# A change to a kernel

A Trainium2 kernel in raw Bass. Each change is traced through the code before it is run; then its result is given, and at the end why.

## The inputs

The reference program's inputs, by name, type and shape:

~~~text
x: float32 [16, 256, 256]
cond_1024: float32 [16, 256]
L0_cond_conv_b: float32 [256]
L0_cond_Wp: float32 [256, 128]
L0_cond_bp: float32 [128]
L0_cond_Ws: float32 [256, 64]
L0_cond_bs: float32 [64]
L0_cond_A_log: float32 [64]
L0_cond_dt_log: float32 [64]
L0_cond_Wo: float32 [64, 256]
L0_cond_bo: float32 [256]
L1_cond_Wx: float32 [256, 256]
L1_cond_Wh: float32 [256, 256]
L1_cond_b: float32 [256]
~~~

## The kernel

This version passes the check below.

~~~python
import concourse.bass as bass
from concourse import mybir
from contextlib import ExitStack
FP32 = mybir.dt.float32
BF16 = mybir.dt.bfloat16
ACT = mybir.ActivationFunctionType
ALU = mybir.AluOpType
SQUARE_SCALE = 0.5188665390014648
LOG1P = [(-0.042396362870931625, 0.8761447668075562), (-0.7386612892150879, 0.7267640233039856),
         (-1.2038626670837402, 0.11630015820264816), (0.5237411260604858, 0.29748833179473877)]
class Chunk:
    def __init__(self, lap, at):
        self.lap, self.at = lap, at
    def __add__(self, d):
        return Chunk(self.lap, self.at + d)
    def count(self, per_chunk, plus):
        v = per_chunk * self.at + plus
        return v if isinstance(self.lap, int) else self.lap * (4 * per_chunk) + v
    def laps(self, per_lap, plus=0):
        v = per_lap * (self.at // 4 + 1 + plus)
        return v if isinstance(self.lap, int) else self.lap * per_lap + v
    @property
    def slot(self):
        return self.at % 4
    @property
    def pair(self):
        return self.at % 2
def build(nc, x, cond, conv_b, Wp, bp, Ws, bs, A_log, dt_log, Wo, bo, Wx, Wh, b, out):
    B, L, D = x.shape
    N = Ws.shape[1]
    TAPS = B
    P = 128
    HALVES = D // P
    STEPS = 16
    COLS = STEPS * B
    CHUNKS = L // STEPS
    RING = 4
    HALO = (TAPS - 1) * B
    TILE_T = P // B
    TILES = COLS // P
    BH = B // 2
    POOL_TAPS = 8
    PE_TAPS = {1: (6, 4), 2: (3, 3)}
    FIRST_POOL_TAPS = {1: (4, 4), 2: (5, 5)}
    PRODUCT_BUFFERS = 4
    FIRST_LOOPED, LAPS = 1, 3
    assert CHUNKS == FIRST_LOOPED + RING * LAPS + 3 and 2 * N == P and TILES == 2 and HALVES == 2
    ctx = ExitStack()
    with ctx:
        def sb(name, shape, dt=FP32):
            return ctx.enter_context(nc.sbuf_tensor(name, shape, dt))
        def sem(name):
            return ctx.enter_context(nc.semaphore(name))
        most_diagonals = max(max(n) for n in PE_TAPS.values())
        Wp_sb = sb("Wp_sb", [P, HALVES, 2 * N])
        Ws_sb = sb("Ws_sb", [P, HALVES, N])
        Wx_sb = sb("Wx_sb", [P, HALVES, D])
        Wh_sb = sb("Wh_sb", [P, HALVES, D])
        diagonals = sb("diagonals", [P, HALVES, most_diagonals, P])
        Wo_bo = sb("Wo_bo", [N + 1, D])
        Wo_boT = sb("Wo_boT", [P, HALVES, N + 1])
        Wox = sb("Wox", [N + 1, D])
        b_row = sb("b_row", [N + 1, D])
        cond_rows = sb("cond_rows", [B + 1, D])
        bp_row = sb("bp_row", [1, 2 * N])
        n_rows = sb("n_rows", [3, N])
        columns = sb("columns", [P, HALVES * (TAPS + 1) + 4])
        taps = columns[:, 0:HALVES * (TAPS + 1)].rearrange("p (h k) -> p h k", h=HALVES)
        conv_bT = taps[:, :, TAPS]
        after = HALVES * (TAPS + 1)
        bp_col = columns[:, after:after + 1]
        bs_col = columns[:, after + 1:after + 2]
        logs = columns[:, after + 2:after + 4]
        warm = sb("warm", [P, len(LOG1P)])
        logs_abs = sb("logs_abs", [P, 2])
        logs_exp = sb("logs_exp", [P, 2])
        logs_squares = sb("logs_squares", [P, len(LOG1P), 2])
        logs_sp = sb("logs_sp", [P, 2])
        dt_A = sb("dt_A", [P, 1])
        decay = sb("decay", [P, 1])
        decays = sb("decays", [P, BH, STEPS])
        ident = sb("ident", [P, P])
        x_rows = sb("x_rows", [P, RING, TILES, D])
        x_again = sb("x_again", [P, RING, TILES, D])
        xT = sb("xT", [P, HALVES, HALO + RING * COLS])
        products = sb("products", [P, PRODUCT_BUFFERS, COLS])
        pool_conv = sb("pool_conv", [P, 2, HALVES, COLS])
        conv = sb("conv", [P, 2, HALVES, COLS])
        z_abs = sb("z_abs", [P, BH, STEPS])
        z_exp = sb("z_exp", [P, BH, STEPS])
        z_squares = sb("z_squares", [P, len(LOG1P), BH, STEPS])
        z_relu = sb("z_relu", [P, BH, STEPS])
        shifts = sb("shifts", [P, len(LOG1P)])
        u_sb = sb("u_sb", [P, BH, STEPS])
        c_tanh = sb("c_tanh", [P, BH, STEPS])
        drive = sb("drive", [P, BH, STEPS])
        state = sb("state", [P, 2, BH, STEPS])
        yT = sb("yT", [N + 1, RING, COLS])
        hT = sb("hT", [P, RING, HALVES, COLS])
        out_rows = sb("out_rows", [P, RING, D])
        BANK = 512
        psum = ctx.enter_context(nc.psum_tensor("psum", [P, 8 * BANK], FP32))
        rec_ps = [psum[:, 2 * q * BANK:2 * (q + 1) * BANK].rearrange("p (m n) -> p m n", m=HALVES)
                  for q in range(2)]
        xt_ps, proj_ps, *out_ps = [psum[:, q * BANK:(q + 1) * BANK] for q in range(4, 8)]
        w_in = {n: sem("in_" + n) for n in ("Wp", "Ws", "Wx", "Wh", "Wo", "bo", "b", "cond", "conv_b", "vectors")}
        rows_in = [sem(f"rows_in{r}") for r in range(RING)]
        again_in = [sem(f"again_in{r}") for r in range(RING)]
        cleared = sem("cleared")
        ident_ready = sem("ident_ready")
        taps_ps_ready = sem("taps_ps_ready")
        vectors_ps_ready = sem("vectors_ps_ready")
        vectors_ready = sem("vectors_ready")
        shifts_ready = sem("shifts_ready")
        diagonals_ready = sem("diagonals_ready")
        diagonal_sums = sem("diagonal_sums")
        taps_ready = sem("taps_ready")
        WoT_ps_ready = sem("WoT_ps_ready")
        WoT_ready = sem("WoT_ready")
        Wox_ps_ready = sem("Wox_ps_ready")
        Wox_copied = sem("Wox_copied")
        Wox_ready = sem("Wox_ready")
        consts = sem("consts")
        logs_act = sem("logs_act")
        xt_ps_ready = sem("xt_ps_ready")
        xt_ready = sem("xt_ready")
        halo_ready = sem("halo_ready")
        pool_step = sem("pool_step")
        product_ready = sem("product_ready")
        pool_base = [sem(f"pool_base{h}") for h in range(HALVES)]
        conv_step = [sem(f"conv_step{h}") for h in range(HALVES)]
        conv_ready = [sem(f"conv_ready{h}") for h in range(HALVES)]
        proj_ready = sem("proj_ready")
        abs_ready = sem("abs_ready")
        exp_ready = sem("exp_ready")
        squares_ready = sem("squares_ready")
        relu_ready = sem("relu_ready")
        u_ready = sem("u_ready")
        tanh_ready = sem("tanh_ready")
        tail_step = sem("tail_step")
        y_ready = sem("y_ready")
        mm_ready = sem("mm_ready")
        h_ready = sem("h_ready")
        out_ps_ready = sem("out_ps_ready")
        out_ready = sem("out_ready")
        stored = [sem(f"stored{r}") for r in range(RING)]
        block = ctx.enter_context(nc.Block())
        CLEARED = 4
        FIRST_AT = dict(project=3, transposes=0, evacuate=2, absolutes=5, exponential=6, squares={7: (0, 1), 8: (2, 3)},
                        relus=9, inputs=10, tanhs=11,
                        tail={7: (0,), 8: (1,), 9: (2,), 10: (3, 4), 11: (5, 6), 12: (7, 8), 13: (9,)})
        USUAL_AT = dict(project=0, transposes=4, evacuate=6, absolutes=2, exponential=3,
                        squares={4: (0,), 5: (1,), 6: (2,), 7: (3,)}, relus=8, inputs=9, tanhs=10,
                        tail={5: (0,), 6: (1,), 7: (2,), 8: (3,), 9: (4,), 10: (5,), 11: (6, 7), 12: (8, 9)})
        CARRIED = 7
        CHAIN = len(LOG1P) + 4
        def windows(eng, window):
            for w in range(FIRST_LOOPED):
                window(Chunk(0, w), w)
            with eng.Fori(0, LAPS) as lap:
                for w in range(RING):
                    window(Chunk(lap, FIRST_LOOPED + w), None)
            for w in range(CHUNKS - 3, CHUNKS):
                window(Chunk(0, w), w)
        PRODUCTS = HALVES * POOL_TAPS
        SUMS = HALVES * (POOL_TAPS - 1)
        FIRST_SUMS = sum(FIRST_POOL_TAPS[1]) + sum(FIRST_POOL_TAPS[2])
        def is_early(c):
            return isinstance(c.lap, int) and c.at in PE_TAPS
        def sums_before(c, h, k):
            if is_early(c):
                first = sum(FIRST_POOL_TAPS[1]) * (c.at - 1) + sum(FIRST_POOL_TAPS[c.at][:h]) + k - PE_TAPS[c.at][h]
                return lambda plus: first + plus
            return lambda plus: (c + -3).count(SUMS, FIRST_SUMS + h * (POOL_TAPS - 1) + k - 1 + plus)
        def product_slot(c, h, k):
            return sums_before(Chunk(0, c.at), h, k)(0) % PRODUCT_BUFFERS
        def dve_first(c, h):
            return PE_TAPS[c.at][h] + FIRST_POOL_TAPS[c.at][h] if is_early(c) else POOL_TAPS
        def dve_taps_before(c, h, k):
            steps = [TAPS - 1] + [TAPS - dve_first(Chunk(0, n), h) - 1 for n in PE_TAPS]
            if is_early(c):
                return sum(steps[:c.at]) + k - dve_first(c, h)
            return (c + -3).count(TAPS - POOL_TAPS - 1, sum(steps) + k - POOL_TAPS)
        def stores_before(c):
            v = 16 * (c.at // 2 + 1)
            return v if isinstance(c.lap, int) else c.lap * (16 * RING // 2) + v
        def exists(w, ahead):
            return w is None or 0 <= w + ahead < CHUNKS
        def rows_of(t, c, j):
            first = c.count(STEPS, TILE_T * j)
            return t[:, bass.ds(first, TILE_T), :].rearrange("b t d -> t b d")
        @block.sync
        def _(sp):
            def load(dst, c, done):
                for j in range(TILES):
                    sp.dma_start(dst[:, c.slot, j, :], rows_of(x, c, j)).then_inc(done[c.slot], 16)
            sp.dma_start(cond_rows[0:B, :], cond).then_inc(w_in["cond"], 16)
            load(x_rows, Chunk(0, 0), rows_in)
            load(x_rows, Chunk(0, 1), rows_in)
            sp.dma_start(Wh_sb[:, :, :], Wh.rearrange("(k p) n -> p k n", p=P)).then_inc(w_in["Wh"], 16)
            sp.dma_start(Ws_sb[:, :, :], Ws.rearrange("(k p) n -> p k n", p=P)).then_inc(w_in["Ws"], 16)
            sp.dma_start(Wo_bo[0:N, :], Wo).then_inc(w_in["Wo"], 16)
            sp.dma_start(Wx_sb[:, :, :], Wx.rearrange("(k p) n -> p k n", p=P)).then_inc(w_in["Wx"], 16)
            load(x_rows, Chunk(0, 2), rows_in)
            sp.dma_start(Wp_sb[:, :, :], Wp.rearrange("(k p) n -> p k n", p=P)).then_inc(w_in["Wp"], 16)
            def load_chunk(c):
                sp.wait_ge(xt_ps_ready, c.count(1, -RING + 1))
                load(x_rows, c, rows_in)
                sp.wait_ge(out_ready, c.count(TILES, -(RING - 1) * TILES))
                load(x_again, c, again_in)
            for n in range(RING):
                if n == RING - 1:
                    load(x_rows, Chunk(0, n), rows_in)
                load(x_again, Chunk(0, n), again_in)
            with sp.Fori(0, CHUNKS // RING - 1) as lap:
                for n in range(RING):
                    load_chunk(Chunk(lap, RING + n))
            for k in range(RING):
                sp.wait_ge(stored[k], 16 * (CHUNKS // 2 + 1))
        @block.gpsimd
        def _(pool):
            pool.memset(ident[:, :], 0.0).then_inc(ident_ready, 1)
            for i, (shift, _) in enumerate(LOG1P):
                pool.memset(shifts[:, i:i + 1], shift).then_inc(shifts_ready, 1)
            pool.wait_ge(ident_ready, 1)
            pool.affine_select(out=ident[:, :], in_=ident[:, :], compare_op=ALU.not_equal, fill=1.0,
                               base=0, pattern=[[-1, P]], channel_multiplier=1).then_inc(ident_ready, 1)
            pool.dma_start(bp_row[:, :], bp.rearrange("(o n) -> o n", o=1)).then_inc(w_in["vectors"], 16)
            for row, v in enumerate((bs, A_log, dt_log)):
                pool.dma_start(n_rows[row:row + 1, :], v.rearrange("(o n) -> o n", o=1)).then_inc(w_in["vectors"], 16)
            pool.dma_start(Wo_bo[N:N + 1, :], bo.rearrange("(o n) -> o n", o=1)).then_inc(w_in["bo"], 16)
            def add_taps(c, h, k, first=1):
                p = sums_before(c, h, k)
                pool.wait_ge(product_ready, p(1))
                if k > first:
                    pool.wait_ge(pool_step, p(0))
                else:
                    pool.wait_ge(pool_base[h], c.count(1, 0))
                acc = pool_conv[:, c.pair, h, :]
                ins = pool.tensor_tensor(acc, acc, products[:, product_slot(c, h, k), :], ALU.add)
                ins.then_inc(pool_step, 1)
            pool.wait_ge(taps_ready, 1)
            pool.wait_ge(ident_ready, 2)
            for h in range(HALVES):
                n = max(PE_TAPS[c][h] for c in PE_TAPS)
                pool.tensor_tensor(diagonals[:, h, 0:n, :], ident[:, :].unsqueeze(1).broadcast_to([P, n, P]),
                                   taps[:, h, 0:n].unsqueeze(2).broadcast_to([P, n, P]),
                                   ALU.mult).then_inc(diagonals_ready, 1)
            pool.dma_start(b_row[N:N + 1, :], b.rearrange("(o n) -> o n", o=1)).then_inc(w_in["b"], 16)
            for n in PE_TAPS:
                for h in range(HALVES):
                    for k in range(FIRST_POOL_TAPS[n][h]):
                        add_taps(Chunk(0, n), h, PE_TAPS[n][h] + k, PE_TAPS[n][h])
            def window(c, w):
                if exists(w, 3):
                    for h in range(HALVES):
                        for k in range(1, POOL_TAPS):
                            add_taps(c + 3, h, k)
            windows(pool, window)
        packed = [(0, slice(0, N)), (1, slice(N, P))]
        def unpacked(ap, half):
            return ap.rearrange("p (t b) -> p b t", b=B)[:, half * BH:(half + 1) * BH, :]
        @block.scalar
        def _(act):
            act.dma_start(cond_rows[B:B + 1, :], conv_b.rearrange("(o n) -> o n", o=1)).then_inc(w_in["conv_b"], 16)
            act.wait_ge(shifts_ready, len(LOG1P))
            nc.scalar.activation(warm[:, :], shifts[:, :], ACT.Exp)
            act.wait_ge(taps_ps_ready, 1)
            nc.scalar.activation(columns[:, 0:after], out_ps[0][:, 0:after], ACT.Copy).then_inc(taps_ready, 1)
            def store(c, j):
                k = 2 * c.pair + j
                act.wait_ge(out_ready, c.count(TILES, j + 1))
                act.dma_start(rows_of(out, c, j), out_rows[:, k, :]).then_inc(stored[k], 16)
            def evacuate(c, h):
                if h == 0:
                    act.wait_ge(xt_ps_ready, c.count(1, 1))
                first = HALO + COLS * c.slot
                nc.scalar.activation(xT[:, h, first:first + COLS], xt_ps[:, h * COLS:(h + 1) * COLS],
                                     ACT.Copy).then_inc(xt_ready, 1)
            def history(c, h):
                act.wait_ge(xt_ready, c.count(HALVES, h + 1))
                end = HALO + COLS * RING
                nc.scalar.activation(xT[:, h, 0:HALO], xT[:, h, end - HALO:end], ACT.Copy).then_inc(halo_ready, 1)
            def from_diagonals(n, h):
                act.wait_ge(diagonal_sums, (n - 1) * HALVES + h + 1)
                nc.scalar.activation(pool_conv[:, n % 2, h, :], rec_ps[1][:, h, (n - 1) * COLS:n * COLS], ACT.Identity,
                                     bias=conv_bT[:, h:h + 1]).then_inc(pool_base[h], 1)
            def multiply(c, h, k):
                at = HALO + COLS * c.slot + (k - TAPS + 1) * B
                src = xT[:, h, at:at + COLS]
                weight = taps[:, h, k:k + 1]
                if k == 0:
                    act.wait_ge(xt_ready, c.count(HALVES, h + 1))
                    if c.slot == 0 and c.at >= RING:
                        act.wait_ge(halo_ready, c.laps(HALVES, -1))
                    act.wait_ge(conv_ready[h], c.count(1, -1))
                    nc.scalar.activation(pool_conv[:, c.pair, h, :], src, ACT.Identity, scale=weight,
                                         bias=conv_bT[:, h:h + 1]).then_inc(pool_base[h], 1)
                    return
                if is_early(c) and k == PE_TAPS[c.at][h]:
                    act.wait_ge(xt_ready, c.count(HALVES, h + 1))
                if not (c.at == 1 and is_early(c) and sums_before(c, h, k)(0) < PRODUCT_BUFFERS):
                    act.wait_ge(pool_step, sums_before(c, h, k)(1 - PRODUCT_BUFFERS))
                nc.scalar.activation(products[:, product_slot(c, h, k), :], src, ACT.Copy,
                                     scale=weight).then_inc(product_ready, 1)
            FIRST_PRODUCTS = [(n, h, PE_TAPS[n][h] + k) for n in PE_TAPS for h in range(HALVES)
                              for k in range(FIRST_POOL_TAPS[n][h])]
            FIRST_PRODUCTS += [(3, i // POOL_TAPS, i % POOL_TAPS) for i in range(PRODUCTS - CARRIED)]
            def multiply_first(first, end):
                for n, h, k in FIRST_PRODUCTS[first:end]:
                    multiply(Chunk(0, n), h, k)
            def absolutes(c):
                act.wait_ge(proj_ready, c.count(1, 1))
                if c.at >= 1:
                    act.wait_ge(y_ready, c.count(2, 0))
                for half, rows in packed:
                    nc.scalar.activation(z_abs[rows, :, :], unpacked(proj_ps[0:N, 0:COLS], half), ACT.Abs,
                                         bias=bp_col[0:N, :]).then_inc(abs_ready, 1)
            def exponential(c):
                act.wait_ge(abs_ready, c.count(2, 2))
                nc.scalar.activation(z_exp[:, :, :], z_abs[:, :, :], ACT.Exp, scale=-1.0).then_inc(exp_ready, 1)
            def squares(c, factors):
                if 0 in factors:
                    act.wait_ge(exp_ready, c.count(1, 1))
                for i in factors:
                    nc.scalar.activation(z_squares[:, i, :, :], z_exp[:, :, :], ACT.Square, scale=SQUARE_SCALE,
                                         bias=shifts[:, i:i + 1]).then_inc(squares_ready, 1)
            def relus(c):
                for half, rows in packed:
                    nc.scalar.activation(z_relu[rows, :, :], unpacked(proj_ps[0:N, 0:COLS], half), ACT.Relu,
                                         bias=bp_col[0:N, :]).then_inc(relu_ready, 1)
            def inputs(c):
                for half, rows in packed:
                    nc.scalar.activation(u_sb[rows, :, :], unpacked(proj_ps[0:N, COLS:2 * COLS], half),
                                         ACT.Identity, bias=bs_col[0:N, :]).then_inc(u_ready, 1)
            def tanhs(c):
                for half, rows in packed:
                    last = nc.scalar.activation(c_tanh[rows, :, :], unpacked(proj_ps[N:P, 0:COLS], half),
                                                ACT.Tanh, bias=bp_col[N:P, :])
                    last.then_inc(tanh_ready, 1)
            evacuate(Chunk(0, 0), 0)
            evacuate(Chunk(0, 0), 1)
            act.wait_ge(taps_ready, 1)
            nc.scalar.activation(hT[:, RING - 1, :, COLS - B:COLS], taps[:, :, 0:TAPS], ACT.Copy).then_inc(h_ready, 1)
            evacuate(Chunk(0, 1), 0)
            evacuate(Chunk(0, 1), 1)
            act.wait_ge(vectors_ps_ready, 1)
            nc.scalar.activation(columns[:, after:], out_ps[1][:, 0:4], ACT.Copy).then_inc(vectors_ready, 1)
            act.wait_ge(vectors_ready, 1)
            nc.scalar.activation(logs_abs[:, :], logs, ACT.Abs).then_inc(logs_act, 1)
            act.wait_ge(logs_act, 1)
            nc.scalar.activation(logs_exp[:, :], logs_abs[:, :], ACT.Exp, scale=-1.0).then_inc(logs_act, 1)
            act.wait_ge(logs_act, 2)
            for i in range(len(LOG1P)):
                nc.scalar.activation(logs_squares[:, i, :], logs_exp[:, :], ACT.Square, scale=SQUARE_SCALE,
                                     bias=shifts[:, i:i + 1]).then_inc(logs_act, 1)
            multiply_first(0, 4)
            from_diagonals(1, 0)
            inputs(Chunk(0, 0))
            act.wait_ge(WoT_ps_ready, 1)
            nc.scalar.activation(Wo_boT[:, :, :], out_ps[1][:, 4:4 + HALVES * (N + 1)].rearrange("p (k n) -> p k n", k=HALVES),
                                 ACT.Copy).then_inc(WoT_ready, 1)
            multiply_first(4, 6)
            from_diagonals(1, 1)
            absolutes(Chunk(0, 0))
            exponential(Chunk(0, 0))
            squares(Chunk(0, 0), (0, 1, 2, 3))
            relus(Chunk(0, 0))
            multiply_first(6, 7)
            evacuate(Chunk(0, 2), 0)
            evacuate(Chunk(0, 2), 1)
            tanhs(Chunk(0, 0))
            multiply_first(7, 8)
            act.wait_ge(Wox_ps_ready, 1)
            nc.scalar.activation(Wox[:, :], out_ps[0][0:N + 1, 0:D], ACT.Copy).then_inc(Wox_copied, 1)
            multiply_first(8, 10)
            from_diagonals(2, 0)
            multiply_first(10, 11)
            from_diagonals(2, 1)
            multiply_first(11, 12)
            FIRST_PRODUCTS_AT = [2, 2, 1, 1, 1, 1, 1, 1, 1, 1, 1, 1, 1, 0, 0, 0]
            BEFORE = 12
            assert BEFORE + sum(FIRST_PRODUCTS_AT) == len(FIRST_PRODUCTS)
            def window(c, w):
                for s in range(STEPS):
                    act.wait_ge(mm_ready, c.count(STEPS, s + 1))
                    cols = slice(s * B, (s + 1) * B)
                    nc.scalar.activation(hT[:, c.slot, :, cols], rec_ps[c.pair][:, :, cols], ACT.Tanh).then_inc(h_ready, 1)
                    at = FIRST_AT if w == 0 else USUAL_AT
                    if exists(w, 1):
                        n = c + 1
                        if s == at["absolutes"]:
                            absolutes(n)
                        if s == at["exponential"]:
                            exponential(n)
                        squares(n, at["squares"].get(s, ()))
                        if s == at["relus"]:
                            relus(n)
                        if s == at["inputs"]:
                            inputs(n)
                        if s == at["tanhs"]:
                            tanhs(n)
                    if w == 0:
                        multiply_first(BEFORE + sum(FIRST_PRODUCTS_AT[:s]), BEFORE + sum(FIRST_PRODUCTS_AT[:s + 1]))
                    elif exists(w, 2) and s < CARRIED - 1:
                        for i in range(PRODUCTS - CARRIED + (s + 1 if s else 0), PRODUCTS - CARRIED + s + 2):
                            multiply(c + 2, i // POOL_TAPS, i % POOL_TAPS)
                    if exists(w, 3):
                        if s - at["evacuate"] in (0, 1):
                            evacuate(c + 3, s - at["evacuate"])
                        if w != 0 and s >= CARRIED:
                            multiply(c + 3, (s - CARRIED) // POOL_TAPS, (s - CARRIED) % POOL_TAPS)
                        if (c + 3).slot == RING - 1 and s in (14, 15):
                            history(c + 3, s - 14)
                    if exists(w, -1) and s == 11:
                        store(c + -1, 1)
                    if exists(w, -1) and s == 1:
                        store(c + -1, 0)
            windows(act, window)
            store(Chunk(0, CHUNKS - 1), 0)
            store(Chunk(0, CHUNKS - 1), 1)
        @block.tensor
        def _(pe):
            def transposes(c, j):
                if j == 0:
                    pe.wait_ge(rows_in[c.slot], c.laps(16 * TILES))
                    if c.at >= 1:
                        pe.wait_ge(xt_ready, c.count(HALVES, 0))
                for h in range(HALVES):
                    last = nc.tensor.transpose(xt_ps[:, h * COLS + j * P:h * COLS + (j + 1) * P],
                                               x_rows[:, c.slot, j, h * P:(h + 1) * P], ident[:, :])
                if j == TILES - 1:
                    last.then_inc(xt_ps_ready, 1)
            def xT_of(c, h):
                first = HALO + COLS * c.slot
                return xT[:, h, first:first + COLS]
            def diagonal_taps(n, h):
                pe.wait_ge(diagonals_ready, h + 1)
                pe.wait_ge(xt_ready, n * HALVES + h + 1)
                if n > 1:
                    pe.wait_ge(pool_base[h], n - 1)
                for k in range(PE_TAPS[n][h]):
                    at = HALO + n * COLS + (k - TAPS + 1) * B
                    last = nc.tensor.matmul(rec_ps[1][:, h, (n - 1) * COLS:n * COLS], diagonals[:, h, k, :],
                                            xT[:, h, at:at + COLS], start=k == 0, stop=k == PE_TAPS[n][h] - 1)
                last.then_inc(diagonal_sums, 1)
            def inputs(c, k):
                if k == 0 and c.at >= 1:
                    pe.wait_ge(tanh_ready, c.count(2, 0))
                pe.wait_ge(xt_ready, c.count(HALVES, k + 1))
                nc.tensor.matmul(proj_ps[0:N, COLS:2 * COLS], Ws_sb[:, k, :], xT_of(c, k),
                                 start=k == 0, stop=k == HALVES - 1)
            def project(c, k):
                if k == 0 and c.at == 0 and isinstance(c.lap, int):
                    pe.wait_ge(u_ready, 2)
                pe.wait_ge(conv_ready[k], c.count(1, 1))
                last = nc.tensor.matmul(proj_ps[:, 0:COLS], Wp_sb[:, k, :], conv[:, c.pair, k, :],
                                        start=k == 0, stop=k == HALVES - 1)
                if k == HALVES - 1:
                    last.then_inc(proj_ready, 1)
            ALL, MAIN, REST = slice(0, 256), slice(0, 216), slice(216, 256)
            def drive_x(c, m, k, cols=ALL, start=None):
                if c.at == 1 and isinstance(c.lap, int) and k == 0:
                    pe.wait_ge(pool_base[m], 2)
                nc.tensor.matmul(rec_ps[c.pair][:, m, cols], Wx_sb[:, k, m * P:(m + 1) * P], xT_of(c, k)[:, cols],
                                 start=k == 0 if start is None else start, stop=False, skip_group_check=True)
            def drive_y(c, m):
                if m == 0:
                    pe.wait_ge(y_ready, c.count(2, 2))
                nc.tensor.matmul(rec_ps[c.pair][:, m, 0:COLS], Wox[:, m * P:(m + 1) * P], yT[:, c.slot, :],
                                 start=False, stop=False, skip_group_check=True)
            def out_y(c, j, cols=ALL):
                nc.tensor.matmul(out_ps[j][:, cols], yT[:, c.slot, j * P:(j + 1) * P], Wo_bo[:, cols],
                                 start=cols != REST, stop=False, skip_group_check=True)
            def out_h(c, j):
                pe.wait_ge(h_ready, c.count(STEPS, (j + 1) * TILE_T + 1))
                for m in range(HALVES):
                    last = nc.tensor.matmul(out_ps[j][:, m * P:(m + 1) * P],
                                            hT[:, c.slot, m, j * P:(j + 1) * P], ident[:, :],
                                            is_transpose=True,
                                            start=False, stop=True, skip_group_check=True)
                last.then_inc(out_ps_ready, 1)
            def copies(c, m, s, n):
                bank = (2 * c.pair + m) * BANK
                apart = BANK // 2 - s * B
                return psum[:, bank + s * B:bank + s * B + n * apart].rearrange(
                    "p (d n) -> p d n", n=apart)[:, :, 0:B]
            def step(c, s):
                before = c if s else c + -1
                col = (s - 1) % STEPS * B
                h = [hT[:, before.slot, k, col:col + B] for k in range(HALVES)]
                pe.wait_ge(h_ready, c.count(STEPS, s + 1))
                n = 3 if s else 2
                for m in range(HALVES):
                    for k in range(HALVES):
                        last = nc.tensor.matmul(copies(c, m, s, n), Wh_sb[:, k, m * P:(m + 1) * P],
                                                h[k].unsqueeze(1).broadcast_to([P, n, B]),
                                                start=False, stop=k == 1, skip_group_check=True)
                last.then_inc(mm_ready, 1)
            pe.wait_ge(ident_ready, 2)
            pe.wait_ge(w_in["cond"], 16)
            pe.wait_ge(w_in["conv_b"], 16)
            for h in range(HALVES):
                last = nc.tensor.transpose(out_ps[0][:, h * (TAPS + 1):(h + 1) * (TAPS + 1)],
                                           cond_rows[:, h * P:(h + 1) * P], ident[0:B + 1, 0:B + 1])
            last.then_inc(taps_ps_ready, 1)
            transposes(Chunk(0, 0), 0)
            transposes(Chunk(0, 0), 1)
            transposes(Chunk(0, 1), 0)
            transposes(Chunk(0, 1), 1)
            pe.wait_ge(w_in["vectors"], 16 * 4)
            nc.tensor.transpose(out_ps[1][:, 0:1], bp_row[:, :], ident[0:1, 0:1])
            for rows in range(2):
                last = nc.tensor.matmul(out_ps[1][rows * N:(rows + 1) * N, 1:4], n_rows[:, :],
                                        ident[0:3, 0:3], start=True, stop=True)
            last.then_inc(vectors_ps_ready, 1)
            pe.wait_ge(w_in["Ws"], 16)
            for k in range(HALVES):
                inputs(Chunk(0, 0), k)
            pe.wait_ge(w_in["Wo"], 16)
            pe.wait_ge(w_in["bo"], 16)
            pe.wait_ge(vectors_ready, 1)
            for h in range(HALVES):
                last = nc.tensor.transpose(out_ps[1][:, 4 + h * (N + 1):4 + (h + 1) * (N + 1)], Wo_bo[:, h * P:(h + 1) * P],
                                           ident[0:N + 1, 0:N + 1])
            last.then_inc(WoT_ps_ready, 1)
            diagonal_taps(1, 0)
            diagonal_taps(1, 1)
            pe.wait_ge(w_in["Wp"], 16)
            for k in range(HALVES):
                project(Chunk(0, 0), k)
            transposes(Chunk(0, 2), 0)
            transposes(Chunk(0, 2), 1)
            pe.wait_ge(w_in["Wx"], 16)
            pe.wait_ge(WoT_ready, 1)
            pe.wait_ge(taps_ready, 1)
            for k in range(HALVES):
                last = nc.tensor.matmul(out_ps[0][0:N + 1, 0:D], Wo_boT[:, k, :], Wx_sb[:, k, :],
                                        start=k == 0, stop=k == HALVES - 1)
            last.then_inc(Wox_ps_ready, 1)
            for m in range(HALVES):
                for k in range(HALVES):
                    drive_x(Chunk(0, 0), m, k)
            diagonal_taps(2, 0)
            diagonal_taps(2, 1)
            pe.wait_ge(Wox_ready, 1)
            pe.wait_ge(cleared, CLEARED)
            for m in range(HALVES):
                drive_y(Chunk(0, 0), m)
            pe.wait_ge(w_in["Wh"], 16)
            DRIVE_X_AT = (6, 7, 8, 9)
            def window(c, w):
                for s in range(STEPS):
                    step(c, s)
                    at = FIRST_AT if w == 0 else USUAL_AT
                    if exists(w, 3) and s - at["transposes"] in (0, 1):
                        transposes(c + 3, s - at["transposes"])
                    if w == 0:
                        if s in (1, 2):
                            inputs(c + 1, s - 1)
                        elif s - at["project"] in (0, 1):
                            project(c + 1, s - at["project"])
                        elif s in DRIVE_X_AT:
                            i = DRIVE_X_AT.index(s)
                            drive_x(c + 1, i // 2, i % 2)
                        elif s in (12, 13):
                            inputs(c + 2, s - 12)
                        elif s >= 14:
                            drive_y(c + 1, s - 14)
                    elif exists(w, 1):
                        n = c + 1
                        if s - at["project"] in (0, 1):
                            project(n, s - at["project"])
                        elif 6 <= s < 10:
                            if s < 8:
                                drive_x(n, 0, s - 6, MAIN, start=False)
                            else:
                                drive_x(n, 1, s - 8)
                        elif s >= 14:
                            drive_y(n, s - 14)
                        if s in (4, 5):
                            drive_x(n, 0, s - 4, REST, start=s == 4)
                        if exists(w, 2) and s in (12, 13):
                            inputs(c + 2, s - 12)
                    if exists(w, -1):
                        if s == 2:
                            out_y(c + -1, 1, MAIN)
                        if s == 3:
                            out_y(c + -1, 1, REST)
                            out_h(c + -1, 1)
                    if s == 10:
                        out_y(c, 0, MAIN)
                    if s == 11:
                        out_y(c, 0, REST)
                        out_h(c, 0)
            windows(pe, window)
            out_y(Chunk(0, CHUNKS - 1), 1)
            out_h(Chunk(0, CHUNKS - 1), 1)
        @block.vector
        def _(dve):
            for k in range(RING):
                dve.sem_inc(stored[k], 16)
            nc.vector.memset(yT[N:N + 1, :, :], 1.0).then_inc(cleared, 1)
            nc.vector.memset(decays[:, :, 1:], 1.0).then_inc(cleared, 1)
            nc.vector.memset(decays[:, :, 0], 0.0).then_inc(cleared, 1)
            nc.vector.memset(state[:, 1, :, :], 0.0).then_inc(cleared, 1)
            def first_taps(h, k):
                start = (TAPS - 1 - k) * B
                acc = conv[:, 0, h, start:COLS]
                src = xT[:, h, HALO:HALO + COLS - start]
                weight = taps[:, h, k:k + 1]
                if k == TAPS - 1:
                    dve.wait_ge(xt_ready, h + 1)
                    ins = nc.vector.tensor_scalar(acc, src, weight, conv_bT[:, h:h + 1], ALU.mult, ALU.add)
                else:
                    dve.wait_ge(conv_step[h], TAPS - 1 - k)
                    ins = nc.vector.scalar_tensor_tensor(out=acc, in0=src, scalar=weight, in1=acc,
                                                         op0=ALU.mult, op1=ALU.add)
                ins.then_inc(conv_step[h] if k else conv_ready[h], 1)
            def taps_of(c, h, k):
                acc = conv[:, c.pair, h, :]
                at = HALO + COLS * c.slot + (k - TAPS + 1) * B
                src = xT[:, h, at:at + COLS]
                weight = taps[:, h, k:k + 1]
                if k == dve_first(c, h):
                    if c.slot == 0 and c.at >= RING:
                        dve.wait_ge(halo_ready, c.laps(HALVES, -1))
                    dve.wait_ge(pool_step, sums_before(c, h, k - 1)(1))
                    so_far = pool_conv[:, c.pair, h, :]
                else:
                    dve.wait_ge(conv_step[h], dve_taps_before(c, h, k))
                    so_far = acc
                ins = nc.vector.scalar_tensor_tensor(out=acc, in0=src, scalar=weight, in1=so_far,
                                                     op0=ALU.mult, op1=ALU.add)
                ins.then_inc(conv_ready[h] if k == TAPS - 1 else conv_step[h], 1)
            def tail(c, i):
                n = len(LOG1P)
                s_now, s_old = state[:, c.pair, :, :], state[:, 1 - c.pair, :, :]
                if 0 < i <= CHAIN:
                    dve.wait_ge(tail_step, c.count(CHAIN, i))
                if i < n:
                    dve.wait_ge(squares_ready, c.count(n, i + 1))
                    so_far = drive if i else z_exp
                    nc.vector.scalar_tensor_tensor(out=drive[:, :, :], in0=z_squares[:, i, :, :], scalar=LOG1P[i][1],
                                                   in1=so_far[:, :, :], op0=ALU.add, op1=ALU.mult).then_inc(tail_step, 1)
                elif i == n:
                    dve.wait_ge(relu_ready, c.count(2, 2))
                    nc.vector.tensor_tensor(drive[:, :, :], drive[:, :, :], z_relu[:, :, :], ALU.add).then_inc(tail_step, 1)
                elif i == n + 1:
                    dve.wait_ge(u_ready, c.count(2, 2))
                    nc.vector.tensor_tensor(drive[:, :, :], drive[:, :, :], u_sb[:, :, :], ALU.mult).then_inc(tail_step, 1)
                elif i == n + 2:
                    nc.vector.scalar_tensor_tensor(out=drive[:, :, 0], in0=s_old[:, :, STEPS - 1], scalar=decay[:, :],
                                                   in1=drive[:, :, 0], op0=ALU.mult, op1=ALU.add).then_inc(tail_step, 1)
                elif i == n + 3:
                    nc.vector.tensor_tensor_scan(s_now.rearrange("p b t -> p (b t)"),
                                                 decays[:, :, :].rearrange("p b t -> p (b t)"),
                                                 drive[:, :, :].rearrange("p b t -> p (b t)"),
                                                 0.0, ALU.mult, ALU.add).then_inc(tail_step, 1)
                else:
                    half = i - CHAIN
                    rows = packed[half][1]
                    if half == 0:
                        dve.wait_ge(tanh_ready, c.count(2, 2))
                    nc.vector.scalar_tensor_tensor(out=unpacked(yT[0:N, c.slot, :], half), in0=c_tanh[rows, :, :],
                                                   scalar=logs_sp[rows, 1:2], in1=s_now[rows, :, :],
                                                   op0=ALU.mult, op1=ALU.mult).then_inc(y_ready, 1)
            TAIL = CHAIN + 2
            def add_x(c, j):
                k = 2 * c.pair + j
                dve.wait_ge(out_ps_ready, c.count(TILES, j + 1))
                if j == 0:
                    dve.wait_ge(again_in[c.slot], c.laps(16 * TILES))
                dve.wait_ge(stored[k], stores_before(c))
                nc.vector.tensor_tensor(out_rows[:, k, :], out_ps[j][:, 0:D], x_again[:, c.slot, j, :],
                                        ALU.add).then_inc(out_ready, 1)
            dve.wait_ge(taps_ready, 1)
            dve.wait_ge(cleared, CLEARED)
            n_factors = len(LOG1P)
            def set_up(i):
                if i:
                    dve.wait_ge(consts, i)
                if i < n_factors:
                    dve.wait_ge(logs_act, i + 3)
                    so_far = logs_sp if i else logs_exp
                    ins = nc.vector.scalar_tensor_tensor(out=logs_sp[:, :], in0=logs_squares[:, i, :], scalar=LOG1P[i][1],
                                                         in1=so_far[:, :], op0=ALU.add, op1=ALU.mult)
                elif i == n_factors:
                    ins = nc.vector.scalar_tensor_tensor(out=logs_sp[:, :], in0=logs, scalar=0.0, in1=logs_sp[:, :],
                                                         op0=ALU.max, op1=ALU.add)
                elif i == n_factors + 1:
                    ins = nc.vector.tensor_tensor(dt_A[:, :], logs_sp[:, 0:1], logs_sp[:, 1:2], ALU.mult)
                elif i == n_factors + 2:
                    ins = nc.vector.tensor_scalar(decay[:, :], dt_A[:, :], -1.0, 1.0, ALU.mult, ALU.add)
                elif i == n_factors + 3:
                    ins = nc.vector.tensor_scalar(decays[:, :, :], decays[:, :, :], decay[:, :], None, ALU.mult)
                ins.then_inc(consts, 1)
            SET_UP = n_factors + 4
            for k in reversed(range(TAPS)):
                for h in range(HALVES):
                    first_taps(h, k)
            dve.wait_ge(vectors_ready, 1)
            for i in range(SET_UP):
                set_up(i)
            dve.wait_ge(consts, SET_UP)
            one_0, one_1, two_0, two_1 = [[(n, h, k) for k in range(dve_first(Chunk(0, n), h), TAPS)]
                                          for n in PE_TAPS for h in range(HALVES)]
            FIRST_TAPS = one_0 + one_1 + two_0[:3]
            for i in range(5):
                FIRST_TAPS += [two_0[3 + i], two_1[i]]
            FIRST_TAPS += two_1[5:]
            IN_TAIL = 4
            FIRST_TAPS_AT = [9, 2, 2, 2, 1, 1, 2, 2, 1, 1, 1, 1, 1, 0, 1, 2, 1]
            assert sum(FIRST_TAPS_AT) == len(FIRST_TAPS)
            for i in range(TAIL):
                tail(Chunk(0, 0), i)
                if 1 <= i <= IN_TAIL:
                    taps_of(Chunk(0, 1), *FIRST_TAPS[i - 1][1:])
            dve.wait_ge(Wox_copied, 1)
            dve.wait_ge(w_in["b"], 16)
            nc.vector.tensor_tensor(Wox[N:N + 1, :], Wox[N:N + 1, :], b_row[N:N + 1, :], ALU.add).then_inc(Wox_ready, 1)
            for n, h, k in FIRST_TAPS[IN_TAIL:FIRST_TAPS_AT[0]]:
                taps_of(Chunk(0, n), h, k)
            TAPS_AT = [(1, 0)] * 7 + [(0, 1)] * 5 + [(0, 0), (0, 1), (1, 1), (0, 1)]
            assert [sum(n[h] for n in TAPS_AT) for h in range(HALVES)] == [TAPS - POOL_TAPS] * HALVES
            def window(c, w):
                tap = [POOL_TAPS] * HALVES
                for s in range(STEPS):
                    steps_of_tail = (FIRST_AT if w == 0 else USUAL_AT)["tail"].get(s, ()) if exists(w, 1) else ()
                    for i in steps_of_tail[:1]:
                        tail(c + 1, i)
                    if w == 0:
                        for n, h, k in FIRST_TAPS[sum(FIRST_TAPS_AT[:s + 1]):sum(FIRST_TAPS_AT[:s + 2])]:
                            taps_of(Chunk(0, n), h, k)
                    elif exists(w, 2):
                        for h in range(HALVES):
                            for _ in range(TAPS_AT[s][h]):
                                taps_of(c + 2, h, tap[h])
                                tap[h] += 1
                    for i in steps_of_tail[1:]:
                        tail(c + 1, i)
                    if exists(w, -1) and s == 4:
                        add_x(c + -1, 1)
                    if s == (15 if w == 0 else 13):
                        add_x(c, 0)
            windows(dve, window)
            add_x(Chunk(0, CHUNKS - 1), 1)
def kernel(x, cond_1024, L0_cond_conv_b, L0_cond_Wp, L0_cond_bp, L0_cond_Ws, L0_cond_bs, L0_cond_A_log,
           L0_cond_dt_log, L0_cond_Wo, L0_cond_bo, L1_cond_Wx, L1_cond_Wh, L1_cond_b):
    import numpy as np
    import concourse.bacc as bacc
    from concourse.bass_utils import run_bass_kernel_spmd
    given = dict(x=x, cond=cond_1024, conv_b=L0_cond_conv_b, Wp=L0_cond_Wp, bp=L0_cond_bp, Ws=L0_cond_Ws,
                 bs=L0_cond_bs, A_log=L0_cond_A_log, dt_log=L0_cond_dt_log, Wo=L0_cond_Wo, bo=L0_cond_bo,
                 Wx=L1_cond_Wx, Wh=L1_cond_Wh, b=L1_cond_b)
    nc = bacc.Bacc("TRN2", target_bir_lowering=False, num_devices=1)
    arrays, args = {}, {}
    for name, a in given.items():
        a = np.ascontiguousarray(a)
        arrays[f"in_{name}"] = a
        args[name] = nc.dram_tensor(f"in_{name}", a.shape, mybir.dt.from_np(a.dtype), kind="ExternalInput").ap()
    args["out"] = nc.dram_tensor("out_dram", x.shape, FP32, kind="ExternalOutput").ap()
    build(nc, **args)
    r = run_bass_kernel_spmd(nc, [arrays], core_ids=[0])
    return r.results[0]["out_dram"]
~~~

## The check

Each version is built for the chip and then run in the instruction-level simulator with its race detector on. The run must end, and the outputs must be finite and agree with the reference within bounds. A version can fail by a data race, a semaphore race, a deadlock, NaN or inf, wrong values, a read of memory that it has not written, or a refusal by the build. The simulator fills memory that was never written with NaN and refuses most reads of bytes that still belong to an earlier tile. The race detector takes semaphore waits and drains, with what follows from them, as order. Queue order serves between TensorE's matmuls and transposes, except in the row-tile case below; on another engine it does not order a compute instruction's write after an earlier compute instruction's read, whatever the distance. It also counts as data races, when nothing orders them, two engines on one PSUM bank and 32-partition quadrant, reads included; two matmuls from different row tiles of one tiling mode into one bank and quadrant; and two Pool instructions in which different Q7 cores both read or both write the same 16 partitions, the cores being counted from each operand's start partition. A wait on an engine's compute instruction covers its earlier compute instructions. Most reads of SBUF or PSUM bytes last written under another tensor's name are refused, padding included.

## Change 1, to the kernel above

~~~diff
--- before.py
+++ after.py
@@ -341,7 +341,7 @@
             evacuate(Chunk(0, 0), 0)
             evacuate(Chunk(0, 0), 1)
             act.wait_ge(taps_ready, 1)
-            nc.scalar.activation(hT[:, RING - 1, :, COLS - B:COLS], taps[:, :, 0:TAPS], ACT.Copy).then_inc(h_ready, 1)
+            nc.scalar.activation(hT[:, RING - 1, :, COLS - B:COLS], taps[:, :, 0:TAPS], ACT.Copy).then_inc(h_ready, HALVES)
             evacuate(Chunk(0, 1), 0)
             evacuate(Chunk(0, 1), 1)
             act.wait_ge(vectors_ps_ready, 1)
@@ -383,9 +383,10 @@
             assert BEFORE + sum(FIRST_PRODUCTS_AT) == len(FIRST_PRODUCTS)
             def window(c, w):
                 for s in range(STEPS):
-                    act.wait_ge(mm_ready, c.count(STEPS, s + 1))
                     cols = slice(s * B, (s + 1) * B)
-                    nc.scalar.activation(hT[:, c.slot, :, cols], rec_ps[c.pair][:, :, cols], ACT.Tanh).then_inc(h_ready, 1)
+                    for m in range(HALVES):
+                        act.wait_ge(mm_ready, c.count(HALVES * STEPS, HALVES * s + m + 1))
+                        nc.scalar.activation(hT[:, c.slot, m, cols], rec_ps[c.pair][:, m, cols], ACT.Tanh).then_inc(h_ready, 1)
                     at = FIRST_AT if w == 0 else USUAL_AT
                     if exists(w, 1):
                         n = c + 1
@@ -473,7 +474,7 @@
                 nc.tensor.matmul(out_ps[j][:, cols], yT[:, c.slot, j * P:(j + 1) * P], Wo_bo[:, cols],
                                  start=cols != REST, stop=False, skip_group_check=True)
             def out_h(c, j):
-                pe.wait_ge(h_ready, c.count(STEPS, (j + 1) * TILE_T + 1))
+                pe.wait_ge(h_ready, c.count(HALVES * STEPS, HALVES * ((j + 1) * TILE_T + 1)))
                 for m in range(HALVES):
                     last = nc.tensor.matmul(out_ps[j][:, m * P:(m + 1) * P],
                                             hT[:, c.slot, m, j * P:(j + 1) * P], ident[:, :],
@@ -489,14 +490,15 @@
                 before = c if s else c + -1
                 col = (s - 1) % STEPS * B
                 h = [hT[:, before.slot, k, col:col + B] for k in range(HALVES)]
-                pe.wait_ge(h_ready, c.count(STEPS, s + 1))
                 n = 3 if s else 2
-                for m in range(HALVES):
-                    for k in range(HALVES):
+                for k in range(HALVES):
+                    pe.wait_ge(h_ready, c.count(HALVES * STEPS, HALVES * s + k + 1))
+                    for m in range(HALVES):
                         last = nc.tensor.matmul(copies(c, m, s, n), Wh_sb[:, k, m * P:(m + 1) * P],
                                                 h[k].unsqueeze(1).broadcast_to([P, n, B]),
                                                 start=False, stop=k == 1, skip_group_check=True)
-                last.then_inc(mm_ready, 1)
+                        if k == 1:
+                            last.then_inc(mm_ready, 1)
             pe.wait_ge(ident_ready, 2)
             pe.wait_ge(w_in["cond"], 16)
             pe.wait_ge(w_in["conv_b"], 16)
~~~

### Trace

**Step 1. The hunks.**
- Hunk 1: the initial-state activation into `hT[:, 3, :, 240:256]` now raises `h_ready` by `HALVES` (2) instead of 1.
- Hunk 2: the ACT window splits one Tanh over both halves into two, for m = 0 and 1. Each waits on `mm_ready`, reads `rec_ps[c.pair][:, m, cols]`, writes `hT[:, c.slot, m, cols]` and raises `h_ready` by 1.
- Hunk 3: the `out_h` wait is rescaled to `HALVES * ((j + 1) * TILE_T + 1)`.
- Hunk 4: `step` makes k the outer loop and m the inner one. A `h_ready` wait stands before each k, and `mm_ready` is raised on each k = 1 matmul.

**Step 2. Shapes and banks.** `TILES == 2` gives COLS = 256, so B = 16 and TILE_T = 8; CHUNKS = 1 + 12 + 3 = 16. `rec_ps[q]` is `psum[:, 2*q*BANK:2*(q+1)*BANK]` split by m, and BANK is 512 fp32, or 2 KiB. Pair 0 therefore has m = 0 in bank 0 and m = 1 in bank 1, while pair 1 has banks 2 and 3. All four quadrants are written, since M = 128.

**Step 3. Do the h_ready counts agree?** Let g = 16·chunk + s. The initial increment gives 2. After both Tanhs of step g the value is 2 + 2(g + 1). Half k of step g needs h of g − 1, which is reached at 2 + 2(g − 1) + k + 1 = 2g + k + 1. The code waits on `c.count(32, 2*s + k + 1)`, the same number.
- g = 0: waits 1 and 2, both met by the initial 2.
- g = 1: wait 3 is met by Tanh m = 0 of step 0, and wait 4 by m = 1.
- Middle, chunk 5, s = 3: g = 83, waits 167 and 168. In the loop, `lap * (4 * 32)` = 128 per lap matches four chunks of 32.
- Last, g = 255: waits 511 and 512, and the final value is 514.

The counts agree.

**Step 4. Do the mm_ready counts agree?** `step` raises it twice, at k = 1 with m = 0 and then m = 1. ACT waits for 2g + m + 1: 1 and 2 at g = 0, 511 and 512 at g = 255. `mm_ready` has no other reader, and each wait covers the finished sum of its half.

**Step 5. out_h.** It needs the initial increment plus 8(j + 1) steps of this chunk, doubled. `c.count(32, 2*(8*(j+1)+1))` for chunk 0, j = 0 is 18 = 2 + 16, so all Tanhs of steps 0 to 7 are complete. For j = 1 it is 34. This matches.

**Step 6. Is there a cycle?** PE at g, k = 0 needs Tanh(g − 1, 0), which needs PE (g − 1, k = 1, m = 0), earlier in the queue. PE at g, k = 1 needs Tanh(g − 1, 1), which needs PE (g − 1, k = 1, m = 1), also earlier. ACT issues m = 0 before m = 1 with nothing between them but the second `mm_ready` wait. The dependence always points back, so no deadlock arises here.

**Step 7. Operands and numeric order.** `hT[:, c.slot, m, cols]` and `rec_ps[c.pair][:, m, cols]` are [128, 16] each, fp32, and the PSUM side is read by ScalarE, which is legal. In each bank the element still gets k = 0 and then k = 1 with `start=False`, so no bits are cleared in between and the sums are unchanged. An increment of 2 on an activation is not the usual one: the Trainium skill's overview puts compute semaphores at 1. No printed line shows the builder refusing it, so it stays a small doubt.

**Step 8. ACT m = 0 against PE (g, k = 1, m = 1).** After the first `mm_ready` increment ACT reads bank 2·pair while PE writes bank 2·pair + 1. These are different banks, so this overlap is allowed.

**Step 9. ACT m = 1 of step g against PE k = 0 of step g + 1.** Could these meet in one bank? Take chunk 0, s = 0.
- PE finishes k = 1 for both m; `mm_ready` reaches 2.
- ACT runs Tanh m = 0, reading bank 0, columns 0 to 15, and `h_ready` becomes 3.
- ACT then runs Tanh m = 1, reading bank 1, columns 0 to 15. `h_ready` will become 4 only when it completes.
- PE at s = 1, k = 0 waits on `h_ready` >= 32·0 + 2·1 + 0 + 1 = 3. Tanh m = 0 alone meets this.
- PE issues k = 0, m = 0 into bank 0, whose reader has finished. It then issues k = 0, m = 1: `copies(0, 1, 1, 3)` starts at 512 + 16 with apart = 240, so it writes columns 16 to 31, 256 to 271 and 496 to 511 of bank 1.

The only later wait, `h_ready` >= 4, stands before k = 1, after that write in the queue. PE's extra work between steps 0 and 1 of window 0 contains no wait on this Tanh: `FIRST_AT["transposes"]` is 0, and `transposes(c + 3, 0)` waits on `rows_in` and on `xt_ready` for evacuations that ACT issued before the window. Nor does the ACT side help: Tanh m = 1 waits on `mm_ready` >= 2, which lies before the new write. Neither access is ordered after the other.

**Step 10. Does disjointness in columns rescue it?** ACT reads columns 0 to 15 and PE writes 16 onwards. The Trainium skill's PSUM page states that TensorE writing while ScalarE reads one bank and quadrant collides even at disjoint columns, and that guarding must go by bank × quadrant. The check counts the same thing. The old code put a single wait for the one Tanh over both halves before any of the four matmuls, which kept them apart.

**Step 11. How often?** In a middle trip, chunk 5 (pair 1), s = 3 to 4, PE at k = 0 waits for 2·84 + 1 = 169 and writes bank 3 for m = 1, while Tanh m = 1 of g = 83 (value 170 when complete) may still read bank 3. At a chunk boundary, s = 15 to 0, the pair changes, so the banks differ. The overlap stands at all 15 inner boundaries of every chunk.

**Step 12. Remaining places.** `drive_x(n, 0, 0, REST, start=True)` at s = 4 writes the other pair's banks, last read by Tanh of window c − 1, step 15. PE has passed the k = 1 wait of `step(c, 0)`, which covers both halves, so that closes. `hT` slots are rewritten four chunks later, behind the `mm_ready` waits, which follow `out_h` in PE's queue. `out_h` writes the out banks, untouched by the change.

**Step 13. Weighing.** Counts, cycles and values hold. The fault is the k = 0, m = 1 matmul of each step s ≥ 1, ordered only after Tanh m = 0 and not after Tanh m = 1 on the same bank. It lacks an order on every schedule and first appears at chunk 0, step 1. The increment by 2 is a lesser, unsupported risk. The forecast is a data race on a PSUM bank.

Verdict before the run: it fails with a data race (chance of passing: 4 in 100).

### Result

The version failed with a data race.

~~~text
PsumBankConflict: PSUM bank conflict (core 0): PE WRITE(psum) and the earlier Activation READ(psum) both use PSUM bank 1, partitions 0-31, and nothing orders them: the earlier instruction is Activation instruction #50 and engine PE is only synchronized with Activation instructions through #49.
Prior Instruction I-678 : ACT Activation wait:S[mm_ready]>=2 out=[dt.float32@hT_set+256:[[2048, 128], [1, 16]]] in=[dt.float32@psum_set+512:[[4096, 128], [1, 16]], 0, 1, 0] func=ActivationFunctionType.Tanh  update:S[h_ready]++1
Current Instruction I-2122 :  PE Matmult out=[dt.float32@psum_set+528:[[4096, 128], [240, 3], [1, 16]]] in=[dt.float32@hT_set:[[2048, 128], [0, 3], [1, 16]], dt.float32@Wh_sb_set+128:[[512, 128], [1, 128]]] start_tensor_calc=False stop_tensor_calc=False tile_size=(128, 128) tile_position=(0, 0) 
~~~

## Trying a fix

Step 9 found this fault. Activation instruction #50 is Tanh m = 1 at s = 0, reading bank 1 at offset 512; the matmul writing offset 528 is s = 1, k = 0, m = 1, and its wait covers only #49, Tanh m = 0.

~~~diff
--- before.py
+++ after.py
@@ -492,7 +492,8 @@
                 h = [hT[:, before.slot, k, col:col + B] for k in range(HALVES)]
                 n = 3 if s else 2
-                for k in range(HALVES):
-                    pe.wait_ge(h_ready, c.count(HALVES * STEPS, HALVES * s + k + 1))
-                    for m in range(HALVES):
+                for m in range(HALVES):
+                    for k in range(HALVES):
+                        if m == 0:
+                            pe.wait_ge(h_ready, c.count(HALVES * STEPS, HALVES * s + k + 1))
                         last = nc.tensor.matmul(copies(c, m, s, n), Wh_sb[:, k, m * P:(m + 1) * P],
                                                 h[k].unsqueeze(1).broadcast_to([P, n, B]),
~~~

With m outermost, only the k = 0, m = 0 matmul runs before the second h_ready wait, and its bank was read by the finished Tanh m = 0. Both m = 1 matmuls follow Tanh m = 1. Each k = 1 matmul still raises mm_ready in the order m = 0, m = 1, so all counts stay. The split waits and Tanhs remain. A hidden later fault is the main risk, and a small one. Chance of passing: 94 in 100.

The patched version passed the check.

The run confirms that the patched order closes the bank conflict and that no further fault showed in the check; the patched version was not run on a chip. The patch cures the fault and keeps the split Tanhs and both waits. It gives up one overlap: the k = 0, m = 1 matmul no longer starts before the second Tanh ends. With k kept outermost, the second `h_ready` wait could instead stand before that matmul.

## Why change 1 failed

The rule that decides the case goes by PSUM bank and 32-partition quadrant, not by column: a TensorE write and a ScalarE read there need an order. It comes from the check and from the Trainium skill's PSUM page.

In the first kernel, the single `pe.wait_ge(h_ready, c.count(STEPS, s + 1))` before all four matmuls covered one Tanh over both halves.

On a chip an overlap would raise `PSUM_COLLISION` and could corrupt the read, by the same page (not run).

The trace in hindsight. The forecast before the first run was right. Step 9 decided it, and step 10 gave the right rule for disjoint columns.

Recounting gives 511 and 512 as the last waits, 514 as the final `h_ready`, and 169 against 170 for chunk 5.

The doubt in step 7 about `then_inc(h_ready, HALVES)` is settled for the build and the simulator, since the patched version keeps that line. The pass settles nothing about the chip.

To carry over. When one semaphore wait is split so that matmuls can start after the first half of an activation, list every PSUM bank and 32-partition quadrant written before the second wait. Check that the last access by any other engine there is ordered before the write, by the first wait or by another, even where the columns differ.
